# A change to a kernel

A Trainium2 kernel in Tile. Each change is traced through the code before it is run; then its result is given, and at the end why.

## The reference

~~~python
import numpy as np
import jax
import jax.numpy as jnp
def _softmax(x, axis=-1):
    return jax.nn.softmax(x, axis=axis)
def _gelu(x):
    return jax.nn.gelu(x, approximate=True)
def _silu(x):
    return jax.nn.silu(x)
def _sigmoid(x):
    return jax.nn.sigmoid(x)
def _layernorm(x, axis=-1, eps=1e-05):
    m = jnp.mean(x, axis=axis, keepdims=True)
    v = jnp.var(x, axis=axis, keepdims=True)
    return (x - m) / jnp.sqrt(v + eps)
def _scatter_add(tgt, idx, src, axis=0):
    return tgt.at[idx].add(src)
def _segment_sum(src, seg, n):
    return jax.ops.segment_sum(src, seg, n)
kernel_name = 'mk_flamingo_gated_d1_seqx_r8_866368'
def setup_inputs(seed: int=0):
    np.random.seed(seed)
    _w = jnp.asarray
    def _rec_inputs():
        import jax
        import jax.numpy as jnp
        _rk = jax.random.key(seed)
        x = -0.0002928 + 1 * jax.random.normal(jax.random.fold_in(_rk, 1), (8, 256, 128), jnp.float32)
        _lenS = 256 - jax.random.randint(jax.random.fold_in(_rk, 7), (8,), 0, max(1, 256 // 4) + 1, jnp.int32)
        _lenS2 = 1601 - jax.random.randint(jax.random.fold_in(_rk, 8), (8,), 0, max(1, 1601 // 4) + 1, jnp.int32)
        _ctx_1024P = jax.random.normal(jax.random.fold_in(_rk, 11), (8, 16, 128), jnp.float32)
        _ctx_1024c = jax.random.dirichlet(jax.random.fold_in(_rk, 511), 0.3 * jnp.ones((16,), jnp.float32), (8, 1601))
        _ctx_1024t = jnp.einsum('bsk,bkd->bsd', _ctx_1024c, _ctx_1024P)
        _ctx_1024t = _ctx_1024t * jax.lax.rsqrt(jnp.mean(jnp.square(_ctx_1024t)) + 1e-12) * 0.953939
        ctx_1024 = -1.39393e-06 + 0.999914 * (_ctx_1024t + 0.3 * jax.random.normal(jax.random.fold_in(_rk, 611), (8, 1601, 128), jnp.float32))
        _validS = jnp.arange(256)[None, :] < _lenS[:, None]
        _validS2 = jnp.arange(1601)[None, :] < _lenS2[:, None]
        _causal = jnp.tril(jnp.ones((256, 256), dtype=bool))
        mask_BxS2_bf0 = jnp.logical_not(jnp.ones((8, 1601), dtype=bool))
        _g = jax.random.normal(jax.random.fold_in(_rk, 9001), (2, 1), jnp.float32)
        _g = jnp.sign(_g) * jnp.maximum(jnp.abs(_g), 1.0) + (_g == 0) * 1.0
        g_xattn = _g[0]
        g_ffn = _g[1]
        return (x, ctx_1024, mask_BxS2_bf0, g_xattn, g_ffn)
    x, ctx_1024, mask_BxS2_bf0, g_xattn, g_ffn = _rec_inputs()
    def _L0_xattn_setup():
        import jax, jax.numpy as jnp
        import numpy as np
        B, S, D = (2, 256, 128)
        H, DK, DV = (16, 64, 64)
        NEG_INF = -1e+30
        key = jax.random.key(seed)
        ks = jax.random.split(key, 12)
        s = 0.02
        return {'queries': jax.random.normal(ks[0], (B, S, D), jnp.float32), 'keys': jax.random.normal(ks[1], (B, S, D), jnp.float32), 'values': jax.random.normal(ks[2], (B, S, D), jnp.float32), 'mask': jnp.zeros((B, S), dtype=bool), 'Wq': jax.random.normal(ks[3], (D, H * DK), jnp.float32) * s, 'bq': jnp.zeros((H * DK,), jnp.float32), 'Wk': jax.random.normal(ks[4], (D, H * DK), jnp.float32) * s, 'bk': jnp.zeros((H * DK,), jnp.float32), 'Wv': jax.random.normal(ks[5], (D, H * DV), jnp.float32) * s, 'bv': jnp.zeros((H * DV,), jnp.float32), 'Wo': jax.random.normal(ks[6], (H * DV, D), jnp.float32) * s, 'bo': jnp.zeros((D,), jnp.float32)}
    _L0_xattn_all = _L0_xattn_setup()
    _L0_xattn_in = {k: v for k, v in _L0_xattn_all.items() if k in ('Wq', 'bq', 'Wk', 'bk', 'Wv', 'bv', 'Wo', 'bo')}
    del _L0_xattn_all
    def _L0_ffn_setup():
        import jax, jax.numpy as jnp
        import numpy as np
        E, D, H = (8, 128, 512)
        B, S = (4, 512)
        TEMPERATURE = 1.0
        key = jax.random.key(seed)
        ks = jax.random.split(key, 7)
        sc = 0.02
        return {'x': jax.random.normal(ks[0], (B, S, D), dtype=jnp.float32), 'W1': jax.random.normal(ks[1], (E, D, H), dtype=jnp.float32) * sc, 'b1': jax.random.normal(ks[2], (E, H), dtype=jnp.float32) * sc, 'W2': jax.random.normal(ks[3], (E, H, D), dtype=jnp.float32) * sc, 'b2': jax.random.normal(ks[4], (E, D), dtype=jnp.float32) * sc, 'Wr': jax.random.normal(ks[5], (D, E), dtype=jnp.float32) * sc, 'br': jax.random.normal(ks[6], (E,), dtype=jnp.float32) * sc}
    _L0_ffn_all = _L0_ffn_setup()
    _L0_ffn_in = {k: v for k, v in _L0_ffn_all.items() if k in ('W1', 'b1', 'W2', 'b2', 'Wr', 'br')}
    del _L0_ffn_all
    return {'x': x, 'ctx_1024': ctx_1024, 'mask_BxS2_bf0': mask_BxS2_bf0, 'g_xattn': g_xattn, 'g_ffn': g_ffn, 'L0_xattn_Wq': _L0_xattn_in['Wq'], 'L0_xattn_bq': _L0_xattn_in['bq'], 'L0_xattn_Wk': _L0_xattn_in['Wk'], 'L0_xattn_bk': _L0_xattn_in['bk'], 'L0_xattn_Wv': _L0_xattn_in['Wv'], 'L0_xattn_bv': _L0_xattn_in['bv'], 'L0_xattn_Wo': _L0_xattn_in['Wo'], 'L0_xattn_bo': _L0_xattn_in['bo'], 'L0_ffn_W1': _L0_ffn_in['W1'], 'L0_ffn_b1': _L0_ffn_in['b1'], 'L0_ffn_W2': _L0_ffn_in['W2'], 'L0_ffn_b2': _L0_ffn_in['b2'], 'L0_ffn_Wr': _L0_ffn_in['Wr'], 'L0_ffn_br': _L0_ffn_in['br']}
def reference(x, ctx_1024, mask_BxS2_bf0, g_xattn, g_ffn, L0_xattn_Wq, L0_xattn_bq, L0_xattn_Wk, L0_xattn_bk, L0_xattn_Wv, L0_xattn_bv, L0_xattn_Wo, L0_xattn_bo, L0_ffn_W1, L0_ffn_b1, L0_ffn_W2, L0_ffn_b2, L0_ffn_Wr, L0_ffn_br):
    import jax
    import jax.numpy as jnp
    def _L0_xattn_ref(queries, keys, values, mask, Wq, bq, Wk, bk, Wv, bv, Wo, bo):
        import jax, jax.numpy as jnp
        import numpy as np
        B, S, D = (2, 256, 128)
        H, DK, DV = (16, 64, 64)
        NEG_INF = -1e+30
        b, sq, _ = queries.shape
        sk = keys.shape[1]
        q = (queries @ Wq + bq).reshape(b, sq, H, DK).transpose(0, 2, 1, 3)
        k = (keys @ Wk + bk).reshape(b, sk, H, DK).transpose(0, 2, 1, 3)
        v = (values @ Wv + bv).reshape(b, sk, H, DV).transpose(0, 2, 1, 3)
        scores = jnp.einsum('bhqd,bhkd->bhqk', q, k) / jnp.sqrt(jnp.float32(DK))
        scores = jnp.where(mask[:, None, None, :], NEG_INF, scores)
        causal = jnp.triu(jnp.ones((sq, sk), dtype=bool), k=1)
        scores = jnp.where(causal[None, None], NEG_INF, scores)
        attn = jax.nn.softmax(scores, axis=-1)
        out = jnp.einsum('bhqk,bhkd->bhqd', attn, v)
        out = out.transpose(0, 2, 1, 3).reshape(b, sq, H * DV)
        return out @ Wo + bo
    def _L0_ffn_ref(x, W1, b1, W2, b2, Wr, br):
        import jax, jax.numpy as jnp
        import numpy as np
        E, D, H = (8, 128, 512)
        B, S = (4, 512)
        TEMPERATURE = 1.0
        routing_logits = (x @ Wr + br) / TEMPERATURE
        routing_probs = jax.nn.softmax(routing_logits, axis=-1)
        indices = jnp.argmax(routing_probs, axis=-1)
        out = jnp.zeros_like(x)
        num_experts = W1.shape[0]
        for i in range(num_experts):
            mask = (indices == i).astype(x.dtype)[..., None]
            xi = x * mask
            h = jax.nn.relu(xi @ W1[i] + b1[i])
            out = out + (h @ W2[i] + b2[i])
        return out
    x = x + jnp.tanh(g_xattn[0]) * _L0_xattn_ref(_layernorm(x, axis=-1), ctx_1024, ctx_1024, mask_BxS2_bf0, L0_xattn_Wq, L0_xattn_bq, L0_xattn_Wk, L0_xattn_bk, L0_xattn_Wv, L0_xattn_bv, L0_xattn_Wo, L0_xattn_bo)
    x = x + jnp.tanh(g_ffn[0]) * _L0_ffn_ref(_layernorm(x, axis=-1), L0_ffn_W1, L0_ffn_b1, L0_ffn_W2, L0_ffn_b2, L0_ffn_Wr, L0_ffn_br)
    return x
_drawn_inputs = setup_inputs
def setup_inputs(seed=0):
    import zlib
    import numpy as np
    out = dict(_drawn_inputs(seed))
    spreads = {'L0_xattn_bq': (0.0, 0.8),
     'L0_xattn_bk': (0.0, 0.8),
     'L0_xattn_bv': (0.0, 0.1),
     'L0_xattn_bo': (0.0, 0.1)}
    factors = {'L0_xattn_Wq': 8.0, 'L0_xattn_Wk': 8.0, 'L0_ffn_b1': 3.915, 'L0_ffn_br': 2.689}
    for name, (base, spread) in spreads.items():
        noise = np.random.default_rng([zlib.crc32(name.encode()), seed]).standard_normal(out[name].shape)
        drawn = base * np.exp(spread * noise) if base else spread * noise
        out[name] = jnp.asarray(drawn.astype(out[name].dtype))
    for name, factor in factors.items():
        out[name] = (out[name] * factor).astype(out[name].dtype)
    return out
~~~

## The kernel

This version passes the check below.

~~~python
from contextlib import ExitStack
import concourse.bass as bass
import concourse.tile as tile
from concourse import mybir
from concourse.masks import make_identity
from concourse._compat import with_exitstack
F32 = mybir.dt.float32
BF16 = mybir.dt.bfloat16
U8 = mybir.dt.uint8
AF = mybir.ActivationFunctionType
ALU = mybir.AluOpType
AX = mybir.AxisListType
PSUM = bass.MemoryType.PSUM
P = 128
B, S, D = 8, 256, 128
SK = 1601
H, DK = 16, 64
E, FF = 8, 512
NPAIR = B // 2
NC = H // 2
NHC = FF // P
EPS = 1e-5
NEG = -1e30
NEG_ALL = -1e29
U0, K0, K1, U1, SW = 1, 2, 130, 386, 387
@with_exitstack
def tile_gated_xattn_moe(
    ctx: ExitStack,
    tc: tile.TileContext,
    x, cx, mask, g_x, g_f, wq, bq, wk, bk, wv, bv, wo, bo, w1, b1, w2, b2, wr, br, out,
):
    nc = tc.nc
    const = ctx.enter_context(tc.tile_pool(name="const", bufs=1))
    p1 = ctx.enter_context(tc.tile_pool(name="p1", bufs=1))
    p2 = ctx.enter_context(tc.tile_pool(name="p2", bufs=2))
    p3 = ctx.enter_context(tc.tile_pool(name="p3", bufs=3))
    p4 = ctx.enter_context(tc.tile_pool(name="p4", bufs=4))
    ps_s = ctx.enter_context(tc.tile_pool(name="ps_s", bufs=2, space=PSUM))
    ps_t = ctx.enter_context(tc.tile_pool(name="ps_t", bufs=2, space=PSUM))
    ps_o = ctx.enter_context(tc.tile_pool(name="ps_o", bufs=1, space=PSUM))
    ps_f = ctx.enter_context(tc.tile_pool(name="ps_f", bufs=1, space=PSUM))
    ps_m = ctx.enter_context(tc.tile_pool(name="ps_m", bufs=2, space=PSUM))
    def misc(name):
        return ps_m.tile([P, 512], F32, tag="misc", name=name)
    x_sb = [const.tile([P, 4, D], F32, name=f"x_{p}") for p in range(NPAIR)]
    c_sb = [const.tile([P, 4, D], F32, name=f"c_{p}") for p in range(NPAIR)]
    def load_x(eng, p):
        eng.dma_start(
            out=x_sb[p].rearrange("p (b t) d -> p b t d", b=2),
            in_=x[2 * p : 2 * p + 2].rearrange("b (t p) d -> p b t d", p=P),
        )
    def load_c(eng, p):
        for b in range(2):
            eng.dma_start(
                out=c_sb[p][:, 2 * b : 2 * b + 2], in_=cx[2 * p + b, 0:S, :].rearrange("(t p) d -> p t d", p=P)
            )
    wq_sb = const.tile([P, H * DK], F32, name="wq_sb")
    wk_sb = const.tile([P, H * DK], F32, name="wk_sb")
    wv_sb = const.tile([P, H * DK], F32, name="wv_sb")
    wo_sb = const.tile([P, NC, D], F32, name="wo_sb")
    w1_sb = const.tile([P, E, FF], F32, name="w1_sb")
    w2_sb = const.tile([P, E, NHC, D], F32, name="w2_sb")
    wr_sb = const.tile([P, E], F32, name="wr_sb")
    bo_sb = const.tile([1, D], F32, name="bo_sb")
    br_sb = const.tile([P, E], F32, name="br_sb")
    g_sb = const.tile([P, 2], F32, name="g_sb")
    mask_sb = const.tile([P, B, S], U8, name="mask_sb")
    NB = 3 * NC + E * NHC + E
    brow = const.tile([NB, P], F32, name="brow")
    load_x(nc.sync, 0)
    load_c(nc.scalar, 0)
    nc.gpsimd.dma_start(out=mask_sb, in_=mask[:, 0:S].partition_broadcast(P))
    for i, b_ in enumerate((bq, bk, bv)):
        nc.scalar.dma_start(out=brow[i * NC : (i + 1) * NC, :], in_=b_.rearrange("(c p) -> c p", p=P))
    nc.scalar.dma_start(out=brow[24:56, :], in_=b1.rearrange("e (c p) -> (e c) p", p=P))
    nc.scalar.dma_start(out=brow[56:64, :], in_=b2)
    nc.sync.dma_start(out=wq_sb, in_=wq)
    nc.sync.dma_start(out=wk_sb, in_=wk)
    nc.sync.dma_start(out=wv_sb, in_=wv)
    nc.scalar.dma_start(out=g_sb[:, 0:1], in_=g_x.partition_broadcast(P))
    nc.scalar.dma_start(out=g_sb[:, 1:2], in_=g_f.partition_broadcast(P))
    nc.scalar.dma_start(out=br_sb, in_=br.partition_broadcast(P))
    nc.scalar.dma_start(out=bo_sb, in_=bo.rearrange("(o d) -> o d", o=1))
    nc.scalar.dma_start(out=wr_sb, in_=wr)
    nc.sync.dma_start(out=wo_sb, in_=wo.rearrange("(c p) d -> p c d", p=P))
    load_x(nc.sync, 1)
    load_c(nc.sync, 1)
    nc.sync.dma_start(out=w1_sb, in_=w1.rearrange("e d f -> d e f"))
    nc.sync.dma_start(
        out=w2_sb.rearrange("p e c d -> p (e c) d"), in_=w2.rearrange("e (c p) d -> p (e c) d", p=P)
    )
    for p in range(2, NPAIR):
        load_x(nc.sync, p)
        load_c(nc.sync, p)
    ident = const.tile([P, P], F32, name="ident")
    make_identity(nc, ident)
    ident_bf = const.tile([P, P], BF16, name="ident_bf")
    nc.vector.tensor_copy(ident_bf, ident)
    ones = const.tile([P, P], F32, name="ones")
    nc.vector.memset(ones, 1.0)
    mhalf = const.tile([P, 4], F32, name="mhalf")
    nc.vector.memset(mhalf, -0.5)
    sel = const.tile([E, E, P], F32, name="sel")
    nc.vector.tensor_copy(sel, ident[0:E, 0:E].unsqueeze(2).to_broadcast([E, E, P]))
    sel_bf = const.tile([E, E, P], BF16, name="sel_bf")
    nc.vector.tensor_copy(sel_bf, sel)
    rank = const.tile([P, E], F32, name="rank")
    for e in range(E):
        nc.vector.memset(rank[:, e : e + 1], float(E - e))
    causal = const.tile([P, SW], F32, name="causal")
    nc.gpsimd.memset(causal, 0.0)
    for at in (K0, K1 + P):
        nc.gpsimd.affine_select(
            out=causal[:, at : at + P],
            in_=causal[:, at : at + P],
            compare_op=ALU.is_ge,
            fill=NEG,
            base=0,
            pattern=[[-1, P]],
            channel_multiplier=1,
        )
    bias = const.tile([P, B, SW], BF16, name="bias")
    nc.vector.memset(bias[:, :, 0:1], 0.0)
    nc.vector.memset(bias[:, :, U0 : U0 + 1], NEG_ALL)
    nc.vector.memset(bias[:, :, U1 : U1 + 1], NEG_ALL)
    for at, n in ((K0, P), (K1, S)):
        nc.vector.scalar_tensor_tensor(
            out=bias[:, :, at : at + n],
            in0=mask_sb[:, :, 0:n],
            scalar=NEG,
            in1=causal[:, at : at + n].unsqueeze(1).to_broadcast([P, B, n]),
            op0=ALU.mult,
            op1=ALU.add,
        )
    tg = const.tile([P, 2], F32, name="tg")
    nc.scalar.activation(tg, g_sb, AF.Tanh)
    bt_ps = misc("bt_ps")
    nc.tensor.transpose(bt_ps[:, 0:NB], brow, ident[0:NB, 0:NB])
    bT = const.tile([P, NB], F32, name="bT")
    nc.vector.tensor_copy(bT, bt_ps[:, 0:NB])
    bqT = const.tile([P, NC], F32, name="bqT")
    nc.vector.tensor_scalar(bqT, bT[:, 0:NC], 0.125, None, ALU.mult)
    b2s = const.tile([P, 1], F32, name="b2s")
    nc.vector.tensor_reduce(b2s, bT[:, 56:64], AX.X, ALU.add)
    csum = const.tile([P, B, D], F32, name="csum")
    NR = (SK - S) // P
    TAIL = SK - S - NR * P
    def context_sum(b):
        rest = p2.tile([P, NR, D], F32, tag="rest", name=f"rest_{b}")
        nc.gpsimd.dma_start(out=rest, in_=cx[b, S : S + NR * P, :].rearrange("(p c) d -> p c d", c=NR))
        tail = p2.tile([TAIL, D], F32, tag="tail", name=f"tail_{b}")
        nc.gpsimd.dma_start(out=tail, in_=cx[b, S + NR * P : SK, :])
        add = nc.gpsimd.tensor_tensor
        add(rest[:, 0:5], rest[:, 0:5], rest[:, 5:10], ALU.add)
        add(rest[:, 0:2], rest[:, 0:2], rest[:, 2:4], ALU.add)
        cc = c_sb[b // 2][:, 2 * (b % 2) : 2 * (b % 2) + 2, :]
        add(rest[:, 0:2], rest[:, 0:2], cc, ALU.add)
        add(rest[:, 0], rest[:, 0], rest[:, 1], ALU.add)
        add(csum[:, b], rest[:, 0], rest[:, 4], ALU.add)
        add(csum[0:TAIL, b], csum[0:TAIL, b], tail, ALU.add)
    z0 = const.tile([B, D], F32, name="z0")
    def mean_value():
        cm_ps = misc("cm_ps")
        for b in range(B):
            nc.tensor.matmul(cm_ps[:, b : b + 1], lhsT=csum[:, b], rhs=ones[:, 0:1], start=True, stop=True)
        cm = const.tile([P, B], F32, name="cm")
        nc.vector.tensor_scalar(cm, cm_ps[:, 0:B], 1.0 / SK, None, ALU.mult)
        vm_ps = misc("vm_ps")
        for c in range(NC):
            nc.tensor.matmul(
                vm_ps[:, c * B : (c + 1) * B], lhsT=wv_sb[:, c * P : (c + 1) * P], rhs=cm, start=True, stop=True
            )
        vm = const.tile([P, NC, B], F32, name="vm")
        nc.vector.tensor_copy(vm.rearrange("p c b -> p (c b)"), vm_ps[:, 0 : NC * B])
        z_ps = misc("z_ps")
        for c in range(NC):
            nc.tensor.matmul(z_ps[0:B, 0:D], lhsT=vm[:, c], rhs=wo_sb[:, c], start=(c == 0), stop=(c == NC - 1))
        nc.vector.tensor_copy(z0, z_ps[0:B, 0:D])
    def layernorm(dst, src, name):
        st = p2.tile([P, 4, 6], F32, tag="ln_st", name=f"st_{name}")
        mv = p2.tile([P, 4, 2], F32, tag="ln_mv", name=f"mv_{name}")
        for t in range(4):
            nc.vector.bn_stats(st[:, t], src[:, t])
            nc.vector.bn_aggr(mv[:, t], st[:, t])
        ve = p2.tile([P, 4], F32, tag="ln_ve", name=f"ve_{name}")
        nc.vector.tensor_scalar(ve, mv[:, :, 1], EPS, None, ALU.add)
        rstd = p2.tile([P, 4], F32, tag="ln_rs", name=f"rs_{name}")
        nc.gpsimd.tensor_tensor(rstd, ve, mhalf, ALU.pow)
        for t in range(4):
            nc.vector.tensor_scalar(
                dst[:, t], src[:, t], mv[:, t, 0:1], rstd[:, t : t + 1], ALU.subtract, ALU.mult
            )
    def transposed(dst, src, name):
        ps = misc(f"tr_{name}")
        for t in range(4):
            nc.tensor.transpose(ps[:, t * P : (t + 1) * P], src[:, t], ident)
        nc.vector.tensor_copy(dst, ps)
    xT, cT, qT, kT, vS, attT, umask = {}, {}, {}, {}, {}, {}, {}
    def prologue(p):
        cT[p] = p2.tile([P, 512], F32, tag="cT", name=f"cT_{p}")
        transposed(cT[p], c_sb[p], f"c{p}")
        xn = p1.tile([P, 4, D], F32, tag="xn", name=f"xn_{p}")
        layernorm(xn, x_sb[p], f"x{p}")
        xT[p] = p2.tile([P, 512], F32, tag="xT", name=f"xT_{p}")
        transposed(xT[p], xn, f"x{p}")
    def project(p, c):
        cols = slice(c * P, (c + 1) * P)
        q_ps = misc(f"q_{p}_{c}")
        nc.tensor.matmul(q_ps, lhsT=wq_sb[:, cols], rhs=xT[p], start=True, stop=True)
        qT[p, c] = p3.tile([P, 512], F32, tag="qT", name=f"qT_{p}_{c}")
        nc.scalar.activation(qT[p, c], q_ps, AF.Identity, bias=bqT[:, c : c + 1], scale=0.125)
        k_ps = misc(f"k_{p}_{c}")
        nc.tensor.matmul(k_ps, lhsT=wk_sb[:, cols], rhs=cT[p], start=True, stop=True)
        kT[p, c] = p3.tile([P, 512], F32, tag="kT", name=f"kT_{p}_{c}")
        nc.scalar.activation(kT[p, c], k_ps, AF.Identity, bias=bT[:, NC + c : NC + c + 1])
        if c % 4 == 0:
            v = p2.tile([P, 4, 512], F32, tag="v", name=f"v_{p}_{c // 4}")
            for t in range(4):
                v_ps = misc(f"v_{p}_{c}_{t}")
                nc.tensor.matmul(
                    v_ps, lhsT=cT[p][:, t * P : (t + 1) * P], rhs=wv_sb[:, c * P : c * P + 512], start=True, stop=True
                )
                nc.vector.tensor_copy(v[:, t], v_ps)
            vS[p, c // 4] = v
    def where(s):
        return s // 32, (s % 32) // 4, (s % 4) // 2, s % 2
    prob, probT, out_ps = {}, {}, {}
    def scores(s):
        p, c, b, j = where(s)
        rows = slice(DK * j, DK * (j + 1))
        q, k = qT[p, c], kT[p, c]
        sc = ps_s.tile([P, 512], F32, tag="sc", name=f"sc_{s}")
        nc.tensor.matmul(sc[:, 0:SW], lhsT=ident_bf, rhs=bias[:, 2 * p + b], start=True, stop=False)
        nc.tensor.matmul(
            sc[:, K0 : K0 + P],
            lhsT=q[rows, b * S : b * S + P],
            rhs=k[rows, b * S : b * S + P],
            start=False,
            stop=False,
        )
        nc.tensor.matmul(
            sc[:, K1 : K1 + S],
            lhsT=q[rows, b * S + P : (b + 1) * S],
            rhs=k[rows, b * S : (b + 1) * S],
            start=False,
            stop=True,
        )
        nmax = p4.tile([P, 2], F32, tag="nmax", name=f"nmax_{s}")
        ssum = p4.tile([P, 2], F32, tag="ssum", name=f"ssum_{s}")
        pr = p4.tile([P, SW], F32, tag="prob", name=f"prob_{s}")
        for t, (lo, hi) in enumerate(((U0, K1), (K1, SW))):
            nc.vector.tensor_reduce(nmax[:, t : t + 1], sc[:, lo:hi], AX.X, ALU.max, negate=True)
            nc.scalar.activation(
                pr[:, lo:hi], sc[:, lo:hi], AF.Exp, bias=nmax[:, t : t + 1], accum_out=ssum[:, t : t + 1]
            )
        if c == 0 and j == 0:
            if b == 0:
                umask[p] = p2.tile([P, 4], F32, tag="um", name=f"um_{p}")
            nc.gpsimd.tensor_copy(umask[p][:, 2 * b : 2 * b + 1], pr[:, U0 : U0 + 1])
            nc.gpsimd.tensor_copy(umask[p][:, 2 * b + 1 : 2 * b + 2], pr[:, U1 : U1 + 1])
        rs = p4.tile([P, 2], F32, tag="rs", name=f"rs_{s}")
        nc.vector.reciprocal(rs, ssum)
        nc.vector.tensor_scalar(pr[:, K0:K1], pr[:, K0:K1], rs[:, 0:1], None, ALU.mult)
        nc.vector.tensor_scalar(pr[:, K1:U1], pr[:, K1:U1], rs[:, 1:2], None, ALU.mult)
        prob[s] = pr
    def turn(s):
        pr = prob.pop(s)
        ps = ps_t.tile([P, 512], F32, tag="pt", name=f"pt_{s}")
        for i in range(3):
            nc.tensor.transpose(ps[:, i * P : (i + 1) * P], pr[:, K0 + i * P : K0 + (i + 1) * P], ident)
        pt = p3.tile([P, 3 * P], F32, tag="probT", name=f"probT_{s}")
        nc.vector.tensor_copy(pt, ps[:, 0 : 3 * P])
        probT[s] = pt
    def values(s):
        p, c, b, j = where(s)
        if s % 4 == 0:
            out_ps[p, c] = ps_o.tile([P, 2, S], F32, tag="o", name=f"o_{p}_{c}")
        o = out_ps[p, c][DK * j : DK * (j + 1), b]
        pt, v = probT.pop(s), vS[p, c // 4]
        cols = slice((c % 4) * P + DK * j, (c % 4) * P + DK * (j + 1))
        nc.tensor.matmul(o, lhsT=v[:, 2 * b, cols], rhs=pt[:, 0:S], start=True, stop=False)
        nc.tensor.matmul(o[:, P:S], lhsT=v[:, 2 * b + 1, cols], rhs=pt[:, S : S + P], start=False, stop=True)
        if s % 4 == 3:
            attT[p, c] = p1.tile([P, 512], F32, tag="attT", name=f"attT_{p}_{c}", bufs=NC + 2)
            nc.vector.tensor_scalar(
                attT[p, c],
                out_ps.pop((p, c)).rearrange("p b s -> p (b s)"),
                bT[:, 2 * NC + c : 2 * NC + c + 1],
                None,
                ALU.add,
            )
    x1, x2T, route, xm, hid, acc = {}, {}, {}, {}, {}, {}
    def attention_out(p):
        zb_ps = misc(f"zb_{p}")
        for b in range(2):
            nc.tensor.matmul(zb_ps[:, b * D : (b + 1) * D], lhsT=sel[:, 2 * p + b], rhs=z0, start=True, stop=True)
        zb = p2.tile([P, 2, D], F32, tag="zb", name=f"zb_{p}")
        nc.vector.tensor_copy(zb.rearrange("p b d -> p (b d)"), zb_ps[:, 0 : 2 * D])
        y_ps = misc(f"y_{p}")
        y = p1.tile([P, 4, D], F32, tag="y", name=f"ysb_{p}")
        for t in range(4):
            yt = y_ps[:, t * D : (t + 1) * D]
            nc.tensor.matmul(yt, lhsT=ones[0:1, :], rhs=bo_sb, start=True, stop=False)
            for c in range(NC):
                nc.tensor.matmul(
                    yt, lhsT=attT[p, c][:, t * P : (t + 1) * P], rhs=wo_sb[:, c], start=False, stop=(c == NC - 1)
                )
        for t in range(4):
            nc.vector.scalar_tensor_tensor(
                y[:, t], zb[:, t // 2], umask[p][:, t : t + 1], y_ps[:, t * D : (t + 1) * D], ALU.mult, ALU.add
            )
        x1[p] = p2.tile([P, 4, D], F32, tag="x1", name=f"x1_{p}")
        nc.vector.scalar_tensor_tensor(x1[p], y, tg[:, 0:1], x_sb[p], ALU.mult, ALU.add)
    def norm2(p):
        xn = p1.tile([P, 4, D], F32, tag="xn2", name=f"xn2_{p}")
        layernorm(xn, x1[p], f"y{p}")
        x2T[p] = p2.tile([P, 512], F32, tag="x2T", name=f"x2T_{p}")
        transposed(x2T[p], xn, f"y{p}")
    def router(p):
        lg_ps = misc(f"lg_{p}")
        for t in range(4):
            nc.tensor.matmul(
                lg_ps[:, t * E : (t + 1) * E], lhsT=x2T[p][:, t * P : (t + 1) * P], rhs=wr_sb, start=True, stop=True
            )
        lg = p2.tile([P, 4, E], F32, tag="lg", name=f"lgs_{p}")
        nc.vector.tensor_tensor(
            lg,
            lg_ps[:, 0 : 4 * E].rearrange("p (t e) -> p t e", e=E),
            br_sb.unsqueeze(1).to_broadcast([P, 4, E]),
            ALU.add,
        )
        best = p2.tile([P, 4], F32, tag="best", name=f"best_{p}")
        nc.vector.tensor_reduce(best, lg, AX.X, ALU.max)
        eq = p2.tile([P, 4, E], F32, tag="eq", name=f"eq_{p}")
        nc.vector.tensor_tensor(eq, lg, best.unsqueeze(2).to_broadcast([P, 4, E]), ALU.is_equal)
        nc.vector.tensor_tensor(eq, eq, rank.unsqueeze(1).to_broadcast([P, 4, E]), ALU.mult)
        nc.vector.tensor_reduce(best, eq, AX.X, ALU.max)
        nc.vector.tensor_tensor(eq, eq, best.unsqueeze(2).to_broadcast([P, 4, E]), ALU.is_equal)
        oh_ps = misc(f"oh_{p}")
        for t in range(4):
            nc.tensor.transpose(oh_ps[0:E, t * P : (t + 1) * P], eq[:, t], ident)
        route[p] = p2.tile([E, 512], BF16, tag="route", name=f"route_{p}")
        nc.vector.tensor_copy(route[p], oh_ps[0:E, :])
    def masked(p, e):
        ps = misc(f"rb_{p}_{e}")
        nc.tensor.matmul(ps, lhsT=sel_bf[:, e], rhs=route[p], start=True, stop=True)
        xm[p, e] = p2.tile([P, 512], F32, tag="xm", name=f"xm_{p}_{e}")
        nc.vector.tensor_tensor(xm[p, e], x2T[p], ps, ALU.mult)
    def hidden(p, e, hc):
        ps = misc(f"h_{p}_{e}_{hc}")
        nc.tensor.matmul(ps, lhsT=w1_sb[:, e, hc * P : (hc + 1) * P], rhs=xm[p, e], start=True, stop=True)
        h = p3.tile([P, 512], F32, tag="h", name=f"hs_{p}_{e}_{hc}")
        at = 3 * NC + e * NHC + hc
        nc.scalar.activation(h, ps, AF.Relu, bias=bT[:, at : at + 1])
        hid[p, e, hc] = h
    def expert_out(p, e, hc):
        if e == 0 and hc == 0:
            acc[p] = ps_f.tile([P, 512], F32, tag="acc", name=f"acc_{p}")
        nc.tensor.matmul(
            acc[p],
            lhsT=w2_sb[:, e, hc],
            rhs=hid.pop((p, e, hc)),
            start=(e == 0 and hc == 0),
            stop=(e == E - 1 and hc == NHC - 1),
        )
    def finish(p):
        f = p1.tile([P, 512], F32, tag="f", name=f"f_{p}")
        nc.vector.tensor_scalar(f, acc.pop(p), b2s, tg[:, 1:2], ALU.add, ALU.mult)
        ps = misc(f"ft_{p}")
        for t in range(4):
            nc.tensor.transpose(ps[:, t * D : (t + 1) * D], f[:, t * P : (t + 1) * P], ident)
        o = p2.tile([P, 4, D], F32, tag="o", name=f"osb_{p}")
        nc.vector.tensor_tensor(
            o.rearrange("p t d -> p (t d)"), x1[p].rearrange("p t d -> p (t d)"), ps, ALU.add
        )
        nc.sync.dma_start(
            out=out[2 * p : 2 * p + 2].rearrange("b (t p) d -> p b t d", p=P),
            in_=o.rearrange("p (b t) d -> p b t d", b=2),
        )
    NS = 32 * NPAIR
    LAG = 9
    prologue(0)
    project(0, 0)
    for s in range(NS + 32 + LAG + 2):
        p, r = s // 32, s % 32
        if s < 32 and s % 4 == 1:
            context_sum(s // 4)
        if s < NS:
            scores(s)
            if r == 22 and p + 1 < NPAIR:
                prologue(p + 1)
            if s % 4 == 1 and s + 3 < NS:
                project((s + 3) // 32, ((s + 3) % 32) // 4)
        f = s - 32 - LAG
        if 0 <= f < NS:
            if f % 32 == 0:
                masked(f // 32, 0)
            hidden(f // 32, (f % 32) // NHC, f % NHC)
            if f % NHC == 1 and (f % 32) // NHC + 1 < E:
                masked(f // 32, (f % 32) // NHC + 1)
        if 0 <= s - 2 < NS:
            turn(s - 2)
        if 0 <= f - 1 < NS:
            g = f - 1
            expert_out(g // 32, (g % 32) // NHC, g % NHC)
            if g % 32 == 31:
                finish(g // 32)
        if 0 <= s - 3 < NS:
            values(s - 3)
        if s == 32:
            mean_value()
        if p >= 1 and p <= NPAIR:
            if r == 4:
                attention_out(p - 1)
            elif r == 5:
                norm2(p - 1)
            elif r == 7:
                router(p - 1)
_INS = [
    "x", "ctx_1024", "mask_BxS2_bf0", "g_xattn", "g_ffn",
    "L0_xattn_Wq", "L0_xattn_bq", "L0_xattn_Wk", "L0_xattn_bk", "L0_xattn_Wv", "L0_xattn_bv",
    "L0_xattn_Wo", "L0_xattn_bo",
    "L0_ffn_W1", "L0_ffn_b1", "L0_ffn_W2", "L0_ffn_b2", "L0_ffn_Wr", "L0_ffn_br",
]
_OUTS = [((B, S, D), "float32")]
def kernel(**inputs):
    import numpy as _np
    import concourse.bacc as _bacc
    import concourse.tile as _tile
    from concourse import mybir as _mybir
    from concourse.bass_utils import run_bass_kernel_spmd as _run
    nc = _bacc.Bacc("TRN2", target_bir_lowering=False, num_devices=1)
    arrays, args = {}, []
    for name in _INS:
        a = _np.ascontiguousarray(inputs[name])
        arrays[f"in_{name}_dram"] = a
        args.append(nc.dram_tensor(f"in_{name}_dram", a.shape, _mybir.dt.from_np(a.dtype), kind="ExternalInput").ap())
    for i, (shape, dtype) in enumerate(_OUTS):
        dt = _mybir.dt.from_np(_np.dtype(dtype))
        args.append(nc.dram_tensor(f"out_{i}_dram", shape, dt, kind="ExternalOutput").ap())
    with _tile.TileContext(nc) as tc:
        tile_gated_xattn_moe(tc, *args)
    r = _run(nc, [arrays], core_ids=[0])
    got = tuple(r.results[0][f"out_{i}_dram"] for i in range(len(_OUTS)))
    return got[0]
~~~

## The check

Each version is built for the chip and then run in the instruction-level simulator with its race detector on. The run must end, and the outputs must be finite and agree with the reference within bounds. A version can fail by a data race, a semaphore race, a deadlock, NaN or inf, wrong values, a read of memory that it has not written, or a refusal by the build. The simulator fills memory that was never written with NaN and refuses most reads of bytes that still belong to an earlier tile. Tile gives a tile its slot at its first write; tiles of one tag take their slots in the order in which the code first writes them, while other ready work may be reordered; a deadlock over slots is found when the kernel is built.

## Change 1, to the kernel above

~~~diff
--- before.py
+++ after.py
@@ -7,6 +7,7 @@
 F32 = mybir.dt.float32
 BF16 = mybir.dt.bfloat16
 U8 = mybir.dt.uint8
+I32 = mybir.dt.int32
 AF = mybir.ActivationFunctionType
 ALU = mybir.AluOpType
 AX = mybir.AxisListType
@@ -22,6 +23,12 @@
 EPS = 1e-5
 NEG = -1e30
 NEG_ALL = -1e29
+N = B * S
+NT = N // P
+NDYN = NT - 1
+ROW = 264
+WROW = 1156
+AT_W2, AT_C, AT_B1 = FF, 2 * FF, 2 * FF + D
 U0, K0, K1, U1, SW = 1, 2, 130, 386, 387
 @with_exitstack
 def tile_gated_xattn_moe(
@@ -38,8 +45,8 @@
     ps_s = ctx.enter_context(tc.tile_pool(name="ps_s", bufs=2, space=PSUM))
     ps_t = ctx.enter_context(tc.tile_pool(name="ps_t", bufs=2, space=PSUM))
     ps_o = ctx.enter_context(tc.tile_pool(name="ps_o", bufs=1, space=PSUM))
-    ps_f = ctx.enter_context(tc.tile_pool(name="ps_f", bufs=1, space=PSUM))
-    ps_m = ctx.enter_context(tc.tile_pool(name="ps_m", bufs=2, space=PSUM))
+    ps_m = ctx.enter_context(tc.tile_pool(name="ps_m", bufs=3, space=PSUM))
+    dram = ctx.enter_context(tc.tile_pool(name="dram", bufs=1, space=bass.MemoryType.DRAM))
     def misc(name):
         return ps_m.tile([P, 512], F32, tag="misc", name=name)
     x_sb = [const.tile([P, 4, D], F32, name=f"x_{p}") for p in range(NPAIR)]
@@ -58,14 +65,13 @@
     wk_sb = const.tile([P, H * DK], F32, name="wk_sb")
     wv_sb = const.tile([P, H * DK], F32, name="wv_sb")
     wo_sb = const.tile([P, NC, D], F32, name="wo_sb")
-    w1_sb = const.tile([P, E, FF], F32, name="w1_sb")
-    w2_sb = const.tile([P, E, NHC, D], F32, name="w2_sb")
+    ws = const.tile([P, E, WROW], F32, name="ws")
     wr_sb = const.tile([P, E], F32, name="wr_sb")
     bo_sb = const.tile([1, D], F32, name="bo_sb")
     br_sb = const.tile([P, E], F32, name="br_sb")
     g_sb = const.tile([P, 2], F32, name="g_sb")
     mask_sb = const.tile([P, B, S], U8, name="mask_sb")
-    NB = 3 * NC + E * NHC + E
+    NB = 3 * NC + E * NHC
     brow = const.tile([NB, P], F32, name="brow")
     load_x(nc.sync, 0)
     load_c(nc.scalar, 0)
@@ -73,7 +79,6 @@
     for i, b_ in enumerate((bq, bk, bv)):
         nc.scalar.dma_start(out=brow[i * NC : (i + 1) * NC, :], in_=b_.rearrange("(c p) -> c p", p=P))
     nc.scalar.dma_start(out=brow[24:56, :], in_=b1.rearrange("e (c p) -> (e c) p", p=P))
-    nc.scalar.dma_start(out=brow[56:64, :], in_=b2)
     nc.sync.dma_start(out=wq_sb, in_=wq)
     nc.sync.dma_start(out=wk_sb, in_=wk)
     nc.sync.dma_start(out=wv_sb, in_=wv)
@@ -85,13 +90,15 @@
     nc.sync.dma_start(out=wo_sb, in_=wo.rearrange("(c p) d -> p c d", p=P))
     load_x(nc.sync, 1)
     load_c(nc.sync, 1)
-    nc.sync.dma_start(out=w1_sb, in_=w1.rearrange("e d f -> d e f"))
-    nc.sync.dma_start(
-        out=w2_sb.rearrange("p e c d -> p (e c) d"), in_=w2.rearrange("e (c p) d -> p (e c) d", p=P)
-    )
     for p in range(2, NPAIR):
         load_x(nc.sync, p)
         load_c(nc.sync, p)
+    nc.sync.dma_start(out=ws[:, :, 0:FF], in_=w1.rearrange("e d f -> d e f"))
+    for e in range(E):
+        nc.sync.dma_start(
+            out=ws[:, e, AT_W2 : AT_W2 + FF].rearrange("p (c d) -> p c d", d=D),
+            in_=w2[e].rearrange("(c p) d -> p c d", p=P),
+        )
     ident = const.tile([P, P], F32, name="ident")
     make_identity(nc, ident)
     ident_bf = const.tile([P, P], BF16, name="ident_bf")
@@ -102,8 +109,6 @@
     nc.vector.memset(mhalf, -0.5)
     sel = const.tile([E, E, P], F32, name="sel")
     nc.vector.tensor_copy(sel, ident[0:E, 0:E].unsqueeze(2).to_broadcast([E, E, P]))
-    sel_bf = const.tile([E, E, P], BF16, name="sel_bf")
-    nc.vector.tensor_copy(sel_bf, sel)
     rank = const.tile([P, E], F32, name="rank")
     for e in range(E):
         nc.vector.memset(rank[:, e : e + 1], float(E - e))
@@ -140,8 +145,68 @@
     nc.vector.tensor_copy(bT, bt_ps[:, 0:NB])
     bqT = const.tile([P, NC], F32, name="bqT")
     nc.vector.tensor_scalar(bqT, bT[:, 0:NC], 0.125, None, ALU.mult)
-    b2s = const.tile([P, 1], F32, name="b2s")
-    nc.vector.tensor_reduce(b2s, bT[:, 56:64], AX.X, ALU.add)
+    b2_sb = const.tile([E, D], F32, name="b2_sb")
+    nc.scalar.dma_start(out=b2_sb, in_=b2)
+    nc.vector.tensor_copy(
+        ws[:, :, AT_B1 : AT_B1 + NHC], bT[:, 3 * NC : 3 * NC + E * NHC].rearrange("p (e c) -> p e c", c=NHC)
+    )
+    rb1 = const.tile([P, E * NHC], F32, name="rb1")
+    nc.vector.tensor_scalar(rb1, bT[:, 3 * NC : 3 * NC + E * NHC], 0.0, None, ALU.max)
+    ones_bf = const.tile([P, P], BF16, name="ones_bf")
+    nc.vector.memset(ones_bf, 1.0)
+    before = const.tile([P, P], BF16, name="before")
+    nc.gpsimd.memset(before, 1.0)
+    nc.gpsimd.affine_select(
+        out=before, in_=before, compare_op=ALU.is_gt, fill=0.0, base=0, pattern=[[1, P]], channel_multiplier=-1
+    )
+    def counted(name, shape, pattern, base=0, mult=0):
+        i = const.tile([P, *shape], I32, name=f"{name}_i")
+        nc.gpsimd.iota(i, pattern=pattern, base=base, channel_multiplier=mult)
+        f = const.tile([P, *shape], F32, name=name)
+        nc.vector.tensor_copy(f, i)
+        return i, f
+    _, lane = counted("lane", [1], [[0, 1]], 0, 1)
+    _, first = counted("first", [E], [[N, E]])
+    _, fills = counted("fills", [E, NDYN], [[0, E], [P, NDYN]], P)
+    _, num_i = counted("num_i", [NDYN, E], [[1, NDYN], [0, E]])
+    _, num_e = counted("num_e", [NDYN, E], [[0, NDYN], [1, E]])
+    token_i, _ = counted("token", [NT], [[P, NT]], 0, 1)
+    upto = const.tile([P, E, E], F32, name="upto")
+    nc.vector.memset(upto, 0.0)
+    for e in range(E):
+        nc.vector.memset(upto[:, e, 0 : e + 1], 1.0)
+    rows = const.tile([P, NT, ROW], F32, name="rows")
+    nc.vector.tensor_copy(rows[:, :, 2 * D : 2 * D + 1].bitcast(I32), token_i.unsqueeze(2))
+    nc.vector.memset(rows[:, :, 2 * D + 1 : ROW], 0.0)
+    to_i = const.tile([P, E + NDYN], I32, name="to_i")
+    nc.gpsimd.memset(to_i, 2 * N)
+    cb = [const.tile([P, E], F32, name=f"cb_{p}") for p in range(NPAIR)]
+    store = dram.tile([E * N, ROW], F32, name="store")
+    out_rows = out.rearrange("b s d -> (b s) d")
+    def others():
+        part = ws[:, :, AT_C : AT_C + D]
+        for e in range(E):
+            pr = p2.tile([P, NHC, D], F32, tag="rest", name=f"pr_{e}")
+            w = ws[:, e, AT_W2 : AT_W2 + FF].rearrange("p (c d) -> p c d", d=D)
+            r = rb1[:, e * NHC : (e + 1) * NHC].unsqueeze(2).to_broadcast([P, NHC, D])
+            nc.gpsimd.tensor_tensor(pr, w, r, ALU.mult)
+            nc.gpsimd.tensor_tensor(pr[:, 0:2], pr[:, 0:2], pr[:, 2:4], ALU.add)
+            nc.gpsimd.tensor_tensor(part[:, e], pr[:, 0], pr[:, 1], ALU.add)
+        zero = p2.tile([P, E, D], F32, tag="rest", name="zero")
+        for h in range(2):
+            ps = misc(f"zero_{h}")
+            nc.tensor.matmul(
+                ps, lhsT=ones, rhs=part[:, 4 * h : 4 * h + 4], start=True, stop=True
+            )
+            nc.vector.tensor_copy(zero[:, 4 * h : 4 * h + 4].rearrange("p e d -> p (e d)"), ps)
+        all_ps = misc("all_ps")
+        nc.tensor.matmul(all_ps[:, 0:D], lhsT=ones[0:E, :], rhs=b2_sb, start=True, stop=True)
+        total = const.tile([P, D], F32, name="total")
+        nc.vector.tensor_copy(total, all_ps[:, 0:D])
+        for e in range(E):
+            nc.vector.tensor_tensor(total, total, zero[:, e], ALU.add)
+        nc.vector.tensor_tensor(zero, total.unsqueeze(1).to_broadcast([P, E, D]), zero, ALU.subtract)
+        nc.vector.tensor_scalar(ws[:, :, AT_C : AT_C + D], zero, tg[:, 1:2], None, ALU.mult)
     csum = const.tile([P, B, D], F32, name="csum")
     NR = (SK - S) // P
     TAIL = SK - S - NR * P
@@ -289,7 +354,7 @@
                 None,
                 ALU.add,
             )
-    x1, x2T, route, xm, hid, acc = {}, {}, {}, {}, {}, {}
+    x2T = {}
     def attention_out(p):
         zb_ps = misc(f"zb_{p}")
         for b in range(2):
@@ -309,11 +374,12 @@
             nc.vector.scalar_tensor_tensor(
                 y[:, t], zb[:, t // 2], umask[p][:, t : t + 1], y_ps[:, t * D : (t + 1) * D], ALU.mult, ALU.add
             )
-        x1[p] = p2.tile([P, 4, D], F32, tag="x1", name=f"x1_{p}")
-        nc.vector.scalar_tensor_tensor(x1[p], y, tg[:, 0:1], x_sb[p], ALU.mult, ALU.add)
+        nc.vector.scalar_tensor_tensor(
+            rows[:, 4 * p : 4 * p + 4, D : 2 * D], y, tg[:, 0:1], x_sb[p], ALU.mult, ALU.add
+        )
     def norm2(p):
-        xn = p1.tile([P, 4, D], F32, tag="xn2", name=f"xn2_{p}")
-        layernorm(xn, x1[p], f"y{p}")
+        xn = rows[:, 4 * p : 4 * p + 4, 0:D]
+        layernorm(xn, rows[:, 4 * p : 4 * p + 4, D : 2 * D], f"y{p}")
         x2T[p] = p2.tile([P, 512], F32, tag="x2T", name=f"x2T_{p}")
         transposed(x2T[p], xn, f"y{p}")
     def router(p):
@@ -335,53 +401,150 @@
         nc.vector.tensor_tensor(eq, lg, best.unsqueeze(2).to_broadcast([P, 4, E]), ALU.is_equal)
         nc.vector.tensor_tensor(eq, eq, rank.unsqueeze(1).to_broadcast([P, 4, E]), ALU.mult)
         nc.vector.tensor_reduce(best, eq, AX.X, ALU.max)
-        nc.vector.tensor_tensor(eq, eq, best.unsqueeze(2).to_broadcast([P, 4, E]), ALU.is_equal)
-        oh_ps = misc(f"oh_{p}")
-        for t in range(4):
-            nc.tensor.transpose(oh_ps[0:E, t * P : (t + 1) * P], eq[:, t], ident)
-        route[p] = p2.tile([E, 512], BF16, tag="route", name=f"route_{p}")
-        nc.vector.tensor_copy(route[p], oh_ps[0:E, :])
-    def masked(p, e):
-        ps = misc(f"rb_{p}_{e}")
-        nc.tensor.matmul(ps, lhsT=sel_bf[:, e], rhs=route[p], start=True, stop=True)
-        xm[p, e] = p2.tile([P, 512], F32, tag="xm", name=f"xm_{p}_{e}")
-        nc.vector.tensor_tensor(xm[p, e], x2T[p], ps, ALU.mult)
-    def hidden(p, e, hc):
-        ps = misc(f"h_{p}_{e}_{hc}")
-        nc.tensor.matmul(ps, lhsT=w1_sb[:, e, hc * P : (hc + 1) * P], rhs=xm[p, e], start=True, stop=True)
-        h = p3.tile([P, 512], F32, tag="h", name=f"hs_{p}_{e}_{hc}")
-        at = 3 * NC + e * NHC + hc
-        nc.scalar.activation(h, ps, AF.Relu, bias=bT[:, at : at + 1])
-        hid[p, e, hc] = h
-    def expert_out(p, e, hc):
-        if e == 0 and hc == 0:
-            acc[p] = ps_f.tile([P, 512], F32, tag="acc", name=f"acc_{p}")
-        nc.tensor.matmul(
-            acc[p],
-            lhsT=w2_sb[:, e, hc],
-            rhs=hid.pop((p, e, hc)),
-            start=(e == 0 and hc == 0),
-            stop=(e == E - 1 and hc == NHC - 1),
-        )
-    def finish(p):
-        f = p1.tile([P, 512], F32, tag="f", name=f"f_{p}")
-        nc.vector.tensor_scalar(f, acc.pop(p), b2s, tg[:, 1:2], ALU.add, ALU.mult)
-        ps = misc(f"ft_{p}")
-        for t in range(4):
-            nc.tensor.transpose(ps[:, t * D : (t + 1) * D], f[:, t * P : (t + 1) * P], ident)
-        o = p2.tile([P, 4, D], F32, tag="o", name=f"osb_{p}")
+        hot = p2.tile([P, 4, E], BF16, tag="hot", name=f"hot_{p}")
+        nc.vector.tensor_tensor(hot, eq, best.unsqueeze(2).to_broadcast([P, 4, E]), ALU.is_equal)
+        n_ps = misc(f"n_{p}")
+        for t in range(4):
+            at = n_ps[:, t * E : (t + 1) * E]
+            nc.tensor.matmul(at, lhsT=before, rhs=hot[:, t], start=True, stop=(t == 0))
+            for u in range(t):
+                nc.tensor.matmul(at, lhsT=ones_bf, rhs=hot[:, u], start=False, stop=(u == t - 1))
+        for u in range(4):
+            nc.tensor.matmul(n_ps[:, 4 * E : 5 * E], lhsT=ones_bf, rhs=hot[:, u], start=(u == 0), stop=(u == 3))
+        start = first if p == 0 else cb[p - 1]
+        at = p2.tile([P, 4, E], F32, tag="at", name=f"at_{p}")
         nc.vector.tensor_tensor(
-            o.rearrange("p t d -> p (t d)"), x1[p].rearrange("p t d -> p (t d)"), ps, ALU.add
-        )
-        nc.sync.dma_start(
-            out=out[2 * p : 2 * p + 2].rearrange("b (t p) d -> p b t d", p=P),
-            in_=o.rearrange("p (b t) d -> p b t d", b=2),
-        )
+            at,
+            n_ps[:, 0 : 4 * E].rearrange("p (t e) -> p t e", e=E),
+            start.unsqueeze(1).to_broadcast([P, 4, E]),
+            ALU.add,
+        )
+        nc.vector.tensor_tensor(at, at, hot, ALU.mult)
+        pos = p2.tile([P, 4], F32, tag="pos", name=f"pos_{p}")
+        nc.vector.tensor_reduce(pos, at, AX.X, ALU.add)
+        pos_i = p2.tile([P, 4], I32, tag="pos_i", name=f"posi_{p}")
+        nc.vector.tensor_copy(pos_i, pos)
+        nc.vector.tensor_tensor(cb[p], n_ps[:, 4 * E : 5 * E], start, ALU.add)
+        for t in range(4):
+            nc.gpsimd.indirect_dma_start(
+                out=store,
+                out_offset=bass.IndirectOffsetOnAxis(ap=pos_i[:, t : t + 1], axis=0),
+                in_=rows[:, 4 * p + t],
+                in_offset=None,
+                bounds_check=E * N - 1,
+                oob_is_err=True,
+            )
+    valid, chunk_of, expert_of = {}, {}, {}
+    def plan():
+        n = const.tile([P, E], F32, name="n_of")
+        nc.vector.tensor_tensor(n, cb[NPAIR - 1], first, ALU.subtract)
+        ok = const.tile([P, E + NDYN], F32, name="ok")
+        nc.vector.tensor_tensor(ok[:, 0:E], n, lane.to_broadcast([P, E]), ALU.is_gt)
+        big = const.tile([P, E, NDYN], F32, name="big")
+        nc.vector.tensor_tensor(big, n.unsqueeze(2).to_broadcast([P, E, NDYN]), fills, ALU.is_gt)
+        m = const.tile([P, E], F32, name="m_of")
+        nc.vector.tensor_reduce(m, big, AX.X, ALU.add)
+        tri = const.tile([P, E, E], F32, name="tri")
+        nc.vector.tensor_tensor(tri, upto, m.unsqueeze(1).to_broadcast([P, E, E]), ALU.mult)
+        end = const.tile([P, E], F32, name="end_of")
+        nc.vector.tensor_reduce(end, tri, AX.X, ALU.add)
+        wide = const.tile([P, NDYN, E], F32, name="wide")
+        nc.vector.tensor_tensor(wide, end.unsqueeze(1).to_broadcast([P, NDYN, E]), num_i, ALU.is_le)
+        whose = const.tile([P, NDYN], F32, name="whose")
+        nc.vector.tensor_reduce(whose, wide, AX.X, ALU.add)
+        nc.vector.tensor_scalar(whose, whose, float(E - 1), None, ALU.min)
+        nc.vector.tensor_tensor(wide, num_e, whose.unsqueeze(2).to_broadcast([P, NDYN, E]), ALU.is_equal)
+        nc.vector.tensor_tensor(m, m, end, ALU.subtract)
+        both = const.tile([P, NDYN, E], F32, name="both")
+        nc.vector.tensor_tensor(both, wide, m.unsqueeze(1).to_broadcast([P, NDYN, E]), ALU.mult)
+        k = const.tile([P, NDYN], F32, name="k_of")
+        nc.vector.tensor_reduce(k, both, AX.X, ALU.add)
+        nc.vector.scalar_tensor_tensor(k, k, 1.0, num_i[:, :, 0], ALU.add, ALU.add)
+        nc.vector.tensor_tensor(wide, wide, n.unsqueeze(1).to_broadcast([P, NDYN, E]), ALU.mult)
+        left = const.tile([P, NDYN], F32, name="left")
+        nc.vector.tensor_reduce(left, wide, AX.X, ALU.add)
+        nc.vector.scalar_tensor_tensor(left, k, -float(P), left, ALU.mult, ALU.add)
+        nc.vector.tensor_tensor(ok[:, E:], left, lane.to_broadcast([P, NDYN]), ALU.is_gt)
+        ok_i = const.tile([P, E + NDYN], I32, name="ok_i")
+        nc.vector.tensor_copy(ok_i, ok)
+        nc.vector.scalar_tensor_tensor(k, whose, float(NT), k, ALU.mult, ALU.add)
+        to_load = const.tile([P, 2, NDYN], I32, name="to_load")
+        nc.vector.tensor_copy(to_load[:, 0], k)
+        nc.vector.tensor_copy(to_load[:, 1], whose)
+        valid[0] = ok_i
+        chunk_of[0] = to_load
+    chunks = store.rearrange("(c p) r -> c p r", p=P)
+    loaded, weights, xsT, hT = {}, {}, {}, {}
+    NCH = E + NDYN
+    def fetch(i):
+        r = p4.tile([P, ROW], F32, tag="prob", name=f"sorted_{i}")
+        if i < E:
+            nc.sync.dma_start(out=r, in_=chunks[i * NT])
+            weights[i] = ws[:, i]
+        else:
+            j = i - E
+            e = nc.sync.value_load(chunk_of[0][0:1, 1, j : j + 1], min_val=0, max_val=E - 1)
+            w = p2.tile([P, WROW], F32, tag="v", name=f"wd_{i}")
+            nc.sync.dma_start(out=w, in_=ws[:, bass.ds(e, 1), :].rearrange("p o r -> p (o r)"))
+            weights[i] = w
+            c = nc.sync.value_load(chunk_of[0][0:1, 0, j : j + 1], min_val=0, max_val=E * NT - 1)
+            nc.sync.dma_start(out=r, in_=chunks[bass.ds(c, 1)].rearrange("o p r -> (o p) r"))
+        loaded[i] = r
+    def first_layer(i):
+        r, w = loaded[i], weights[i]
+        nc.vector.copy_predicated(to_i[:, i : i + 1], valid[0][:, i : i + 1], r[:, 2 * D : 2 * D + 1].bitcast(I32))
+        ps = misc(f"xs_{i}")
+        nc.tensor.transpose(ps[:, 0:P], r[:, 0:D], ident)
+        xsT = p2.tile([P, P], F32, tag="xsT", name=f"xsT_{i}")
+        nc.vector.tensor_copy(xsT, ps[:, 0:P])
+        h_ps = ps_s.tile([P, 512], F32, tag="sc", name=f"hs_{i}")
+        for c in range(NHC):
+            nc.tensor.matmul(
+                h_ps[:, c * P : (c + 1) * P], lhsT=w[:, c * P : (c + 1) * P], rhs=xsT, start=True, stop=True
+            )
+        h = p3.tile([P, NHC, P], F32, tag="qT", name=f"h_{i}")
+        for c in range(NHC):
+            nc.scalar.activation(
+                h[:, c], h_ps[:, c * P : (c + 1) * P], AF.Relu, bias=w[:, AT_B1 + c : AT_B1 + c + 1]
+            )
+        hT[i] = h
+        nc.gpsimd.tensor_tensor(r[:, D : 2 * D], r[:, D : 2 * D], w[:, AT_C : AT_C + D], ALU.add)
+    def second_layer(i):
+        r, w, h = loaded.pop(i), weights.pop(i), hT.pop(i)
+        ps = ps_t.tile([P, 512], F32, tag="pt", name=f"ys_{i}")
+        for c in range(NHC):
+            nc.tensor.matmul(
+                ps[:, 0:D],
+                lhsT=h[:, c],
+                rhs=w[:, AT_W2 + c * D : AT_W2 + (c + 1) * D],
+                start=(c == 0),
+                stop=(c == NHC - 1),
+            )
+        o = p3.tile([P, D], F32, tag="o", name=f"o_{i}")
+        nc.vector.scalar_tensor_tensor(o, ps[:, 0:D], tg[:, 1:2], r[:, D : 2 * D], ALU.mult, ALU.add)
+        nc.gpsimd.indirect_dma_start(
+            out=out_rows,
+            out_offset=bass.IndirectOffsetOnAxis(ap=to_i[:, i : i + 1], axis=0),
+            in_=o,
+            in_offset=None,
+            bounds_check=N - 1,
+            oob_is_err=False,
+        )
+    def experts():
+        plan()
+        for i in range(3):
+            fetch(i)
+        for i in range(NCH + 1):
+            if i + 3 < NCH:
+                fetch(i + 3)
+            if i < NCH:
+                first_layer(i)
+            if i >= 1:
+                second_layer(i - 1)
     NS = 32 * NPAIR
-    LAG = 9
     prologue(0)
     project(0, 0)
-    for s in range(NS + 32 + LAG + 2):
+    for s in range(NS + 8):
         p, r = s // 32, s % 32
         if s < 32 and s % 4 == 1:
             context_sum(s // 4)
@@ -391,24 +554,14 @@
                 prologue(p + 1)
             if s % 4 == 1 and s + 3 < NS:
                 project((s + 3) // 32, ((s + 3) % 32) // 4)
-        f = s - 32 - LAG
-        if 0 <= f < NS:
-            if f % 32 == 0:
-                masked(f // 32, 0)
-            hidden(f // 32, (f % 32) // NHC, f % NHC)
-            if f % NHC == 1 and (f % 32) // NHC + 1 < E:
-                masked(f // 32, (f % 32) // NHC + 1)
         if 0 <= s - 2 < NS:
             turn(s - 2)
-        if 0 <= f - 1 < NS:
-            g = f - 1
-            expert_out(g // 32, (g % 32) // NHC, g % NHC)
-            if g % 32 == 31:
-                finish(g // 32)
         if 0 <= s - 3 < NS:
             values(s - 3)
         if s == 32:
             mean_value()
+        if s == 36:
+            others()
         if p >= 1 and p <= NPAIR:
             if r == 4:
                 attention_out(p - 1)
@@ -416,6 +569,7 @@
                 norm2(p - 1)
             elif r == 7:
                 router(p - 1)
+    experts()
 _INS = [
     "x", "ctx_1024", "mask_BxS2_bf0", "g_xattn", "g_ffn",
     "L0_xattn_Wq", "L0_xattn_bq", "L0_xattn_Wk", "L0_xattn_bk", "L0_xattn_Wv", "L0_xattn_bv",
~~~

### Trace

1. The hunks in order.
- Constants: `I32`, `N` = 2048, `NT` = 16, `NDYN` = 15, `ROW` = 264, `WROW` = 1156, `AT_W2` = 512, `AT_C` = 1024, `AT_B1` = 1152.
- Pools: `ps_f` removed, `ps_m` goes to `bufs=3`, a DRAM pool added.
- `w1_sb` and `w2_sb` become `ws` [128, 8, 1156]; `NB` drops to 56; the `b2` row load and `sel_bf` go.
- New constants: `b2_sb`, `rb1`, `ones_bf`, `before`, the `counted` tiles, `upto`, `rows` [128, 16, 264], `to_i`, `cb`, the DRAM tile `store` [16384, 264]; `others` uses tag "rest" and "misc".
- `attention_out` and `norm2` write into `rows`.
- `router` counts positions and scatters rows into `store`; `masked`, `hidden`, `expert_out`, `finish` go.
- `plan`, `fetch` (tags "prob", "v"), `first_layer` (tags "misc", "xsT", "sc", "qT"), `second_layer` (tags "pt", `p3` "o"), `experts`.
- The loop runs to `NS + 8`, calls `others` at s = 36, then `experts`.

2. PSUM banks: 2 + 2 + 1 + 3 = 8, equal to the earlier 2 + 2 + 1 + 1 + 2. It fits.

3. SBUF, bytes per partition. Added: `ws` 36992, `rows` 16896, `fills`, `num_i`, `num_e` 2880, `big`, `wide`, `both` 1440, `b2_sb`, `ones_bf`, `before`, `total` 1536, "xsT" 1024, "o" 1536, small tiles about 2500; about 64800. Removed: `w1_sb` and `w2_sb` 32768, `sel_bf` 2048, "x1" 4096, "xn2" 2048, "route" 2048, "xm" 4096, "h" 6144, "f" 2048, old "o" 4096; 59392. Net growth is about 5.4 KB. The old const pool is near 85 KB (`x_sb`, `c_sb` 16384; four attention weights 16384; FFN weights 32768; `bias` 6192; `sel` 4096; `csum` 4096; others about 5500), `p1` about 28.7 KB, `p2` about 53 KB, `p3` 23 KB, `p4` 6.3 KB: about 196 KB.

4. Are `ws` and `rows` written before their reads? `ws` columns 0:512 and 512:1024 come by DMA, 1024:1152 from `others`, 1152:1156 from the `bT` copy: all 1156. `rows` 128:256 come from `attention_out`, 0:128 from `layernorm`, 256 from `token_i`, 257:264 from the memset. At s = 132, 133, 135 (p = 4) the three calls run for pair 3, and 135 is the last trip of `range(136)`. Both tiles are complete.

5. `others`, tag "rest" with two slots: `pr_0` to `pr_7` are each read to the end before the slot is needed two tiles later, and `zero` follows. The value: `total` = Σb2 + Σ relu(b1_e)·W2_e; minus the own expert's term, times `tg[:, 1:2]`, it is what the seven masked experts and all biases add in the reference. The arithmetic agrees.

6. `router`, bank `n_ps`. Does a `start=True` spoil an open group? The Trainium skill, "PSUM — Partial Sum Buffer", states that such a matmul clears the written-bits of the whole bank, not the data, and that matmuls complete in program order. Group t closes before group t + 1 starts, and the total group at columns 32:40 comes last, so finished sums survive. `pos` = `first[e]` + earlier count, unique per token, at most 16383, exact in fp32. Rows of expert e fill `store` rows e·2048 to e·2048 + n_e − 1 and nothing else.

7. Slots of tag "prob" (`p4`, four slots) in `experts`. `fetch(0..2)` take three, trip 0 runs `fetch(3)`, the fourth. Trip 1 writes `fetch(4)` first, and it needs the slot of `sorted_0`, whose last reader is `r[:, D : 2 * D]` in `second_layer(0)`, later in the same trip. Is that a cycle? `second_layer(0)` needs `hT[0]`, a "pt" bank and an "o" slot, none of which depends on `sorted_4`, and other ready work may be reordered. No cycle forms here.

8. Slots of tag "v" (`p2`, two slots). `wd_8` is written on trip 5, `wd_9` on trip 6, `wd_10` on trip 7. `wd_10` needs the slot of `wd_8`, released after `second_layer(8)` on trip 9. That chain needs `sorted_8` (written before `sorted_10`, slot of `sorted_4`), "misc", "xsT", "sc", "qT", "pt" and "o" tiles. The next tiles of those tags in code order belong to chunks 6, 7, 8, none of which reads `wd_10`. `sorted_11` needs `sorted_7` released, which is independent too. On the last fetch, `wd_22` needs `wd_20` released by the same pattern. The dependencies contain no cycle; the prefetch is merely shortened.

9. Bounds of the dynamic index. With m_e the number of extra chunks, Σm ≤ 15. For an unused j, `whose` is capped at 7 and k = j − end_6 + 1, at most 15, so c = 7·16 + k ≤ 127 = `max_val`. For a used j, k ≤ m_e ≤ 15. The index stays inside `chunks`. `left` = n − 128k marks the valid lanes, and it is not positive for unused chunks.

10. Who writes the bytes that `fetch` reads? `nc.sync.dma_start(out=r, in_=chunks[i * NT])` reads all 128 rows of a chunk. By step 6 only n_e rows per expert are written, and no line clears `store`. Σn_e = 2048 over 16384 rows. The 23 fetches read 2944 rows, and at most 2048 rows are ever written, so at least 896 fetched rows were never written, on any routing and any schedule. With about 256 tokens per expert the static chunks i < 8 may be full; the partial last chunk of each expert and the unused chunks among j ≤ 14 are not.

11. What follows from those rows? They arrive in `r` as the NaN fill. `nc.tensor.transpose(ps[:, 0:P], r[:, 0:D], ident)` takes them, `xsT` gets NaN columns, `h_ps`, `h`, the second matmul and `o` carry NaN in those token lanes. Tokens sit on the free axis of `xsT` and on the columns of `lhsT=h[:, c]`, so the matmuls keep them apart from valid lanes; whether the transpose spreads NaN through the identity product, the Trainium skill does not say. `copy_predicated` leaves `to_i` at 2·N = 4096 on invalid lanes, and `bounds_check=N - 1, oob_is_err=False` drops them. The output may therefore stay finite, yet NaN is present in SBUF and PSUM operands on the way.

12. Legality. The GpSimd operands in `others` and `first_layer` are SBUF only. Each VectorE instruction has at most one PSUM input. `hot` in bf16 holds 0 and 1 and accumulates in fp32. The indirect DMAs are issued from GpSimd with unique indices. The printed lines show no operand that a stated rule refuses. The scatters into `store` and `out_rows` name the whole tensor; `store` is a pool tile whose accesses Tile orders, and the `out_rows` writes hit disjoint rows.

13. Weighing. Space, banks and slot chains (steps 2, 3, 7, 8) should let the build pass, with the "v" chain the most exposed. The fault certain on every schedule is step 10: unwritten DRAM rows of `store` are read. Since never-written memory is filled with NaN, not refused as another tile's bytes, it should surface as NaN in `r` and the instructions that consume it; a report as an unwritten read ranks second, a pass through the dropped lanes third. The forecast is failure by NaN on the way.

Verdict before the run: it produces NaN or inf (chance of passing: 14 in 100).

### Result

The version produced NaN or inf.

~~~text
NonfiniteError: store_235 has 31680 nan elements, 93.75%
~~~

## Trying a fix

Step 10 found this. In the message 31680 is 120 · 264 and the percentage makes the whole 33792, 128 · 264: one chunk of `store` read by `fetch` with 8 rows scattered and 120 never written. `store` needs finite bytes before `router` scatters.

~~~diff
--- before.py
+++ after.py
@@ -183,4 +183,11 @@
     cb = [const.tile([P, E], F32, name=f"cb_{p}") for p in range(NPAIR)]
     store = dram.tile([E * N, ROW], F32, name="store")
+    blank = p1.tile([P, ROW], F32, tag="y", name="blank")
+    nc.vector.memset(blank, 0.0)
+    for e in range(E):
+        nc.sync.dma_start(
+            out=store[e * N : (e + 1) * N].rearrange("(c p) r -> p c r", p=P),
+            in_=blank.unsqueeze(1).to_broadcast([P, NT, ROW]),
+        )
     out_rows = out.rearrange("b s d -> (b s) d")
     def others():
~~~

Eight DMAs of 16 chunks zero all 16384 rows; the scatters overlap them and wait, so token rows survive and padding lanes stay finite and are dropped at index 4096. `blank` takes 1056 of the 2048 bytes of tag "y", first needed at s = 36, so space does not grow. The risks are the step-0 source in a DMA and a fault in the dynamic fetches or output scatters that the NaN hid. A pass is the likelier end. Chance of passing: 77 in 100.

The patched version passed the check.

The pass confirms the cause. The patch cures it: every chunk that `fetch` can name now holds zeros or scattered rows, though the patched version was not run on a chip. Among the waits it adds, the first scatters wait for the fills of `store`, and `y` in `attention_out(0)` waits until `blank` has been read by all eight copies. No other printed place needs mending. Whether a narrower fill would do was not tested.

## Why change 1 failed

The rule comes from the check: memory never written is filled with NaN, and the run's message shows that a DMA reading it as its source is already an error, before any compute on the chunk. Before the change no lines kept tokens in a DRAM tile: `masked` multiplied every lane of `x2T[p]`, so each operand was fully written.

On a chip the unwritten lanes would presumably hold stale HBM bytes and keep `to_i` = 4096, beyond `bounds_check=N - 1`.

The trace in hindsight. Step 10 decided it by its count of rows read against rows written. Its about 256 tokens per expert is an assumption that the runs do not settle.

Step 3 undercounts twice. Its "others about 5500" in the old const pool comes to about 9200 (`mask_sb` 2048, `sel_bf` 2048, `causal` 1548, the rest about 3500), so that pool is near 89 KB, not 85. "`p2` about 53 KB" is false too. The old tags give "rest" 10240, "tail" 1024, "cT", "xT", "x1", "x2T", "xm", "o" 4096 each, "v" 16384, "zb" 2048, "route" 2048 and about 900 small: near 57 KB. The old total is then near 205 KB, not 196, and the new one near 210 KB, about 3 KB under the limit of about 208 KiB and not 11. The build accepted the space all the same, and `blank` adds none, since it shares tag "y".

The pass of the patched version bears out steps 7 and 8 on slots and step 9 on the dynamic index. Step 11 has the NaN arrive in `r`, and step 13 expected it to surface "in `r`"; the message names `store`, so the run stopped at the read of `store`, before `r` was used. Step 12's "unique indices" holds for the scatter into `store`; in `second_layer` the invalid lanes of a chunk all carry 4096, and the bounds check drops them. The transpose question of step 11 stays open, for the run stopped before it and the patched version brings no NaN there.

To carry over. When a change scatters a data-dependent number of rows into a DRAM tile and reads it back in fixed chunks, count rows read against rows written and look for a line that fills the tile first. Masking the invalid lanes at the output does not cover the load.
